# Graph attention and edge message passing for a graph neural network

A Trainium2 kernel in raw Bass, and a series of changes to it. Each change is traced through the code, then its result is given.

The attention phase walks through windows of 25 destination nodes, five windows to a block of 125, and counts each window's edges with one-hot matmuls that accumulate in psC[w % 2]. For every window the first two edge tiles get their source rows in head_n by indirect DMA from scr_eye, the third tile's rows stand in third_n, and any further tiles pass through ring_m and ring_n, which the vector engine fills. The scalar engine copies a finished bank to stage, the sync queue spreads it into cnt, and the exponentiated scores in pr are multiplied by these counts and summed over neighbours. No automatic scheduling is used: counted semaphores such as head_free, window_summed, bank_read and third_ready order the engines, and head_m, head_n and third_n each rotate over HEADS = 3 slots.

## The inputs

The reference program's inputs, by name, type and shape:

~~~text
x: float32 [3125, 128]
src: int32 [100000]
dst: int32 [100000]
L0_gnn_kernel: float32 [128, 128]
L0_gnn_kernel_attention: float32 [256, 1]
L1_gnn_Wm1: float32 [256, 256]
L1_gnn_bm1: float32 [256]
L1_gnn_Wm2: float32 [256, 256]
L1_gnn_bm2: float32 [256]
L1_gnn_Wm3: float32 [256, 128]
L1_gnn_bm3: float32 [128]
L1_gnn_Wn1: float32 [256, 256]
L1_gnn_bn1: float32 [256]
L1_gnn_Wn2: float32 [256, 128]
L1_gnn_bn2: float32 [128]
~~~

## The kernel

This version passes the check below. Parts that the changes do not touch are left out, as marked.

~~~python
import concourse.bass as bass
from concourse import mybir
from contextlib import ExitStack
P = 128
N = 3125
D = 128
H = 256
E = 100000
NBLK, BLK = 25, 125
TILES = 784
QROWS, QTILES = 112, 7
ACT_TILES = 4
REAL_ROWS = E // (QTILES * P)
REST = E - REAL_ROWS * QTILES * P
PAD_DST = N
LOAD_ROWS = ((0, 96), (96, REAL_ROWS))
ROW_PARTS = ((0, 112), (112, BLK))
WIN = 25
SBLK, SW = 5, 625
WM = WIN * SBLK
ROWS_A = 16
NWIN = N // WIN
WPB = BLK // WIN
GATHERED = 2
HEAD = GATHERED + 1
TPT = 2
RING = 4
KEYS = TILES + 6
HEADS = 3
STAGES = 3
ROWS_AT = HEADS + 1
PACK = 1024
PR = 4
BPT = 4
TURNS_A = (NBLK - 1) // BPT
BANK_BLKS = 3
CH = -(-NBLK // BANK_BLKS)
CUT_CH = 5
PROB_CUT = CUT_CH * BANK_BLKS * BLK
BANKS_AT = (0, 0, 0, 0, 1, 1, 1, 2, 2, 2)
PROB_CUTS = ((0, PROB_CUT), (PROB_CUT, N))
WEIGH_AT = (2, 4)
LEAKY_AT = (3, 4)
SHIFT_AT = 2
EXP_AT = 0
LOW_AT = 1
CAP_AT = 4
GT = 4
GE = GT * P
GROUPS = TILES // GT
GW = 42
GWM = 3 * GW
GUN = 4
NPAD = N + 1 + GW
STEPS = (N + GW) // GW + 1
EPS_ALPHA = 1e-07
EPS_LN = 1e-05
SLOPE = 0.2
CLIP = 2.0
# ... lines 60 to 64 left out
ALU = mybir.AluOpType
ACT = mybir.ActivationFunctionType
AX = mybir.AxisListType
def bounded(value, low, high):
    return value.with_bounds(min_val=low, max_val=high)
class Counted:
    def __init__(self, ctx, nc, name):
        self.sem = ctx.enter_context(nc.semaphore(name))
        self.n = 0
# ... lines 74 to 77 left out
def index_tables(nc, src, dst, x, w0, att, T, scr_tile, scr_dst, scr_win, scr_pass, scr_eye, table_b):
    with ExitStack() as ctx:
        def sb(name, shape, dt):
            return ctx.enter_context(nc.sbuf_tensor(name, shape, dt))
        EL = QTILES * P
# ... lines 83 to 115 left out
        KB = 3
        psK = [ctx.enter_context(nc.psum_tensor(f"psK{i}", [P, 512], fp32)) for i in range(KB)]
        psT = [ctx.enter_context(nc.psum_tensor(f"psT{i}", [P, 512], fp32)) for i in range(4)]
        keys_read = ctx.enter_context(nc.semaphore("keys_read"))
        w_in = ctx.enter_context(nc.semaphore("w_in"))
        x_in = ctx.enter_context(nc.semaphore("x_in"))
        k_turned = ctx.enter_context(nc.semaphore("k_turned"))
        k_copied = ctx.enter_context(nc.semaphore("k_copied"))
        ka_done = ctx.enter_context(nc.semaphore("ka_done"))
        wk_ready = ctx.enter_context(nc.semaphore("wk_ready"))
        a1b_ready = ctx.enter_context(nc.semaphore("a1b_ready"))
        x_turned = ctx.enter_context(nc.semaphore("x_turned"))
        x_copied = ctx.enter_context(nc.semaphore("x_copied"))
        h_done = ctx.enter_context(nc.semaphore("h_done"))
        h_copied = ctx.enter_context(nc.semaphore("h_copied"))
        s1_done = ctx.enter_context(nc.semaphore("s1_done"))
        s1_copied = ctx.enter_context(nc.semaphore("s1_copied"))
        iota_done = ctx.enter_context(nc.semaphore("iota_done"))
        dst_edges_in = ctx.enter_context(nc.semaphore("dst_edges_in"))
        src_edges_in = ctx.enter_context(nc.semaphore("src_edges_in"))
        padded = ctx.enter_context(nc.semaphore("padded"))
        keys_ready = ctx.enter_context(nc.semaphore("keys_ready"))
        keys_turned = ctx.enter_context(nc.semaphore("keys_turned"))
        tile_range = ctx.enter_context(nc.semaphore("tile_range"))
        range_out = ctx.enter_context(nc.semaphore("range_out"))
        range_back = ctx.enter_context(nc.semaphore("range_back"))
        dst16_ready = ctx.enter_context(nc.semaphore("dst16_ready"))
        dst16_out = ctx.enter_context(nc.semaphore("dst16_out"))
        windows_ready = ctx.enter_context(nc.semaphore("windows_ready"))
        groups_ready = ctx.enter_context(nc.semaphore("groups_ready"))
        windows_out = ctx.enter_context(nc.semaphore("windows_out"))
        tables_out = ctx.enter_context(nc.semaphore("tables_out"))
        tables_back = ctx.enter_context(nc.semaphore("tables_back"))
        passes_done = ctx.enter_context(nc.semaphore("passes_done"))
        step_done = Counted(ctx, nc, "step_done")
        eye_ready = ctx.enter_context(nc.semaphore("eye_ready"))
        eye_out = ctx.enter_context(nc.semaphore("eye_out"))
        zpad_ready = ctx.enter_context(nc.semaphore("zpad_ready"))
        zpad_out = ctx.enter_context(nc.semaphore("zpad_out"))
        block = ctx.enter_context(nc.Block())
        @block.gpsimd
        def _(pool):
            pool.memset(onesf[:, :], 1.0).then_inc(iota_done, 1)
            pool.wait_ge(iota_done, 1)
            pool.affine_select(out=T.ident[:, :], in_=onesf[:, :], compare_op=ALU.is_equal, fill=0.0, base=0,
                               pattern=[[-1, P]], channel_multiplier=1).then_inc(iota_done, 1)
            pool.memset(ones_n[:, :], 1.0).then_inc(eye_ready, 1)
            pool.wait_ge(eye_ready, 1)
            for k in range(SBLK):
                pool.affine_select(out=eye[:, k, :], in_=ones_n[:, :], compare_op=ALU.is_equal, fill=0.0, base=k * BLK,
                                   pattern=[[-1, SW + 1]], channel_multiplier=1).then_inc(eye_ready, 1)
            for out, pattern, base, mult in ((up1[:, :], [[1, TILES]], 1, 0), (down[:, :], [[-1, TILES]], TILES, 0),
                                             (edge[:, :], [[WIN, 2]], 0, WIN),
                                             (steps[:, :], [[GW, STEPS]], 0, 0)):
                pool.iota(out, pattern, base=base, channel_multiplier=mult,
                          allow_small_or_imprecise_dtypes=True).then_inc(iota_done, 1)
            pool.memset(zpad[:, :], 0.0).then_inc(zpad_ready, 1)
            pool.wait_ge(keys_ready, 2)
            for out, pattern in ((T.iota_n[:, :], [[1, SW + 1]]),
                                 (T.iota_m[:, :, :, :], [[WM, WPB], [1, WM + 1], [0, TPT]]),
                                 (T.iota_h[:, :, :, :], [[WM, WPB], [1, WM + 1], [0, HEAD]])):
                pool.iota(out, pattern, base=0, channel_multiplier=0, allow_small_or_imprecise_dtypes=True)
        @block.sync
        def _(sp):
# ... lines 180 to 195 left out
            sp.wait_ge(range_out, 32)
            sp.dma_start(mmb[:, :, :], scr_tile.rearrange("c (o t) -> o c t", o=1).broadcast_to([P, 2, TILES])).then_inc(range_back, 16)
            for c in range(2):
                sp.dma_start(gmm[:, c, :, :], scr_tile[c, :].rearrange("(q r k) -> q r k", r=2, k=GT)).then_inc(range_back, 16)
            sp.wait_ge(eye_ready, 1 + SBLK)
            for a, z in ROW_PARTS:
                sp.dma_start(scr_eye.rearrange("(k p) n -> p k n", p=BLK)[a:z, :, :], eye[a:z, :, :]).then_inc(eye_out, 16)
            sp.wait_ge(dst16_ready, 1)
            sp.dma_start(scr_dst.rearrange("(q n) -> q n", n=EL), dst16[:, :]).then_inc(dst16_out, 16)
# ... lines 205 to 212 left out
            sp.wait_ge(windows_out, 16)
            sp.dma_start(T.win_tab[0:1, 0:NWIN], scr_win.rearrange("(o n) -> o n", o=1)).then_inc(tables_back, 16)
            sp.wait_ge(tables_out, 32)
            sp.dma_start(base_all[:, :], scr_pass[1:2, :].broadcast_to([P, GROUPS])).then_inc(tables_back, 16)
# ... lines 217 to 222 left out
        def _(dve):
# ... lines 224 to 269 left out
            dve.wait_ge(wk_ready, 2)
            dve.tensor_scalar(a1b[:, :], onesf[:, :], wk[:, D:D + 1], None, ALU.mult).then_inc(a1b_ready, 1)
            dve.wait_ge(keys_read, ACT_TILES)
            step(dve.tensor_copy(T.row_keys[:, 0, :], T.edge_keys[:, 0, :]))
# ... lines 274 to 316 left out
        def _(act):
            act.wait_ge(k_turned, 1)
            act.activation(wT[:, :], psT[0][:, 0:P], ACT.Copy).then_inc(k_copied, 1)
            act.activation(wk[:, 0:D], w_sb[:, :], ACT.Copy).then_inc(wk_ready, 1)
            for b in range(NBLK):
                act.wait_ge(x_turned, b + 1)
                act.activation(xT[:, b * BLK:(b + 1) * BLK], psT[1 + b % 3][:, 0:BLK], ACT.Copy).then_inc(x_copied, 1)
                if b == 3:
                    act.wait_ge(ka_done, 1)
                    act.activation(wk[:, D:D + 2], psT[0][:, 256:258], ACT.Copy).then_inc(wk_ready, 1)
            for k in range(ACT_TILES):
                act.wait_ge(keys_turned, k + 1)
                act.activation(T.edge_keys[:, :, 0:TILES].rearrange("p c (q k) -> p c q k", k=QTILES)[:, :, :, k],
                               psK[k % KB][:, 0:4 * QROWS].rearrange("p (c q) -> p c q", c=4), ACT.Copy).then_inc(keys_read, 1)
            for b in range(NBLK):
                act.wait_ge(h_done, b + 1)
                act.activation(T.hx[:, b + 1, :], psT[b % 4][0:BLK, 0:D + 2], ACT.Copy).then_inc(h_copied, 1)
            for c in range(7):
                n0, n1 = c * 512, min(N, (c + 1) * 512)
                act.wait_ge(s1_done, c + 1)
                act.activation(T.s1r[:, n0:n1], psT[c % 4][:, 0:n1 - n0], ACT.Copy).then_inc(s1_copied, 1)
            act.activation(T.s2_low[:, :], T.hx[:, 1:NBLK + 1, D + 1], ACT.Copy, bias=CLIP, scale=SLOPE)
            act.activation(T.s2_up[:, :], T.hx[:, 1:NBLK + 1, D + 1], ACT.Copy, bias=CLIP)
            act.activation(T.hx[:, :, D:D + 1], onesf[0:BLK, 0:NBLK + 1].rearrange("p (b o) -> p b o", o=1), ACT.Copy)
def attention(nc, T, scr_eye, wm1, bm1, table_a, table_b):
    with ExitStack() as ctx:
        def sb(name, shape, dt):
            return ctx.enter_context(nc.sbuf_tensor(name, shape, dt))
        def sem(name):
            return ctx.enter_context(nc.semaphore(name))
        W2 = D + 1
        SWE, WME = SW + 1, WM + 1
        HALF = SWE // 2
        xn = T.x1
        hx, s1r = T.hx, T.s1r
        cnt = sb("cnt", [P, 2, N], fp32)
        pr = sb("pr", [BLK, PR, N], fp32)
        acc = sb("acc", [BLK, NBLK, W2], fp32)
        head_m = sb("head_m", [P, HEADS, WME, HEAD], bf16)
        head_n = sb("head_n", [P, HEADS, GATHERED, SWE], bf16)
        third_n = sb("third_n", [P, HEADS, SWE], bf16)
        ring_m = sb("ring_m", [P, RING, WME, TPT], bf16)
        ring_n = sb("ring_n", [P, RING, TPT, SWE], bf16)
        block_keys = sb("block_keys", [P, 2, 2 * KEYS], i16)
        row_at = sb("row_at", [P, ROWS_AT, GATHERED], i32)
        caps = sb("caps", [BLK, 2], fp32)
        stage = sb("stage", [P, STAGES, SWE], fp32)
        psC = [ctx.enter_context(nc.psum_tensor(f"psC{i}", [P, 2, 512], fp32)) for i in range(2)]
        psO = [ctx.enter_context(nc.psum_tensor(f"psO{i}", [P, 512], fp32)) for i in range(2)]
        psX = ctx.enter_context(nc.psum_tensor("psX", [P, 512], fp32))
        psD = ctx.enter_context(nc.psum_tensor("psD", [P, 512], fp32))
        banks = [psO[0], psO[1], psX, psD]
        NB = 3
        PAIRS = -(-NBLK // 2)
        DM = 4
        DCUTS = -(-WIN // DM)
# ... lines 373 to 378 left out
        rest = pr[:, 3, NB * 2 * H:2 * NB * 2 * H].rearrange("p (s b h) -> p s b h", s=NB, b=2)
        b_st = cnt[0:BLK, 1, 0:NB * 3 * H].bitcast(bf16).rearrange("p (s b c h) -> p s b c h", s=NB, b=2, c=3)
        w = cnt[:, 1, NB * 3 * H:NB * 3 * H + 2 * H]
        b1 = cnt[:, 1, NB * 3 * H + 2 * H:NB * 3 * H + 3 * H]
        cleared = sem("cleared")
        caps_ready = sem("caps_ready")
        head_ready = sem("head_ready")
        head_free = sem("head_free")
        row_ready = sem("row_ready")
        third_ready = sem("third_ready")
        gathered = [[sem(f"row_in{i}_{k}") for k in range(GATHERED)] for i in range(HEADS)]
        ring_ready = [sem(f"ring_ready{i}") for i in range(TPT)]
        keys_shifted = sem("keys_shifted")
        ring_free = sem("ring_free")
        window_summed = sem("window_summed")
        bank_read = sem("bank_read")
        stage_out = [sem(f"stage_out{i}") for i in range(STAGES)]
        sp_order = sem("sp_order_a")
        pool_order = sem("pool_order_a")
        low_ready = sem("low_ready")
        capped_ready = sem("capped_ready")
# ... lines 400 to 423 left out
        def chunk(c):
            return list(range(c * BANK_BLKS, min(NBLK, (c + 1) * BANK_BLKS)))
        def pair(g):
            return list(range(2 * g, min(NBLK, 2 * g + 2)))
# ... lines 428 to 453 left out
            def body(t, v):
                for u in range(WPB):
                    first, end = tiles(u)
                    head(t, v, u, first)
                    with eng.Fori(first + HEAD, end, TPT) as n:
                        n = bounded(n, HEAD, TILES - 1 + HEAD)
                        now = eng.snap(turn, min_val=1, max_val=10**6)
                        tile(n, now, now & (RING - 1), t, v, u)
                        eng.reg_add(turn, turn, 1)
                    after(t, v, u)
                    if u == 1:
                        load(t, v, 2, 4)
                    if u == 3:
                        load(t, v, 4, 5)
                        load(t, v, 5, 7)
            return body
        @block.sync
        def _(sp):
            for s in range(STAGES):
                sp.sem_inc(stage_out[s], 32)
            def body(t, v):
                for u in range(WPB):
                    w = (v + 1) * WPB + u
                    if u == 0:
                        sp.wait_ge(prob_ready, (t * BPT + v + 2) * 2)
                        sp.sem_inc(sp_order, 1)
                    sp.wait_ge(bank_read, t * (BPT * WPB) + w + 3)
                    sp.sem_inc(sp_order, 1)
                    sp.dma_start(cnt[u * WIN:u * WIN + ROWS_A, (v + 1) % 2, :], stage[0:ROWS_A * SBLK, w % STAGES, 0:SW]).then_inc(stage_out[w % STAGES], 16)
                    sp.dma_start(cnt[u * WIN + ROWS_A:(u + 1) * WIN, (v + 1) % 2, :], stage[ROWS_A * SBLK:WM, w % STAGES, 0:SW]).then_inc(stage_out[w % STAGES], 16)
# ... lines 484 to 502 left out
        def _(pool):
            def clear():
                pool.memset(pr[:, 0, :], 0.0).then_inc(cleared, 1)
                pool.memset(hx[:, 0, :], 0.0).then_inc(cleared, 1)
                pool.memset(acc[:, :, :], 0.0).then_inc(cleared, 1)
                pool.wait_ge(cleared, 3)
                pool.sem_inc(prob_ready, 4)
            def pick():
                pool.memset(ones[:, :], 1.0).then_inc(mask_ready, 1)
                pool.memset(mask[:, :], 1.0).then_inc(mask_ready, 1)
                pool.wait_ge(mask_ready, 2)
                pool.affine_select(out=mask[:, :], in_=mask[:, :], compare_op=ALU.is_ge, fill=0.0, base=0,
                                   pattern=[[-SBLK, WIN]], channel_multiplier=1).then_inc(mask_ready, 1)
                pool.wait_ge(mask_ready, 3)
                pool.affine_select(out=mask[:, :], in_=mask[:, :], compare_op=ALU.is_ge, fill=0.0, base=SBLK - 1,
                                   pattern=[[SBLK, WIN]], channel_multiplier=-1).then_inc(mask_ready, 1)
            regs = [pool.alloc_register(f"pool_win{i}") for i in range(WPB)]
            def rows_of(w, u):
                first = pool.snap(pool.snap(regs[u % WPB], min_val=0, max_val=PACK * TILES) >> 10, min_val=0, max_val=TILES - 1)
                pool.tensor_copy(row_at[:, w % ROWS_AT, :], T.edge_keys[:, 1, bass.ds(first, GATHERED)]).then_inc(row_ready, 1)
            pool.reg_load(regs[0:1], T.win_tab[0:1, 0:1])
            rows_of(0, 0)
            def body(t, v):
                made = t * (BPT * WPB) + (v + 1) * WPB + 1
                pool.reg_load(regs[1:WPB], T.win_tab[0:1, bass.ds(made, WPB - 1)])
                pool.reg_load(regs[0:1], T.win_tab[0:1, bass.ds(made + WPB - 1, 1)])
                for u in range(WPB):
                    w = (v + 1) * WPB + u
                    pool.wait_ge(row_ready, t * (BPT * WPB) + w + 1)
                    pool.wait_ge(head_free, t * (BPT * WPB) + w + 1)
                    pool.sem_inc(pool_order, 1)
                    for s in range(GATHERED):
                        pool.indirect_dma_start(head_n[:, w % HEADS, s, :], None, scr_eye,
                                                bass.IndirectOffsetOnAxis(ap=row_at[:, w % ROWS_AT, s:s + 1], axis=0)).then_inc(gathered[w % HEADS][s], 16)
                    rows_of(w + 1, u + 1)
                    if v == -1 and u == 1:
                        clear()
                    if v == 0 and u == 0:
                        pick()
            blocks(pool, body)
            pool.wait_ge(chunk_done, CH + TURNS_A * 2 * CH)
            pool.wait_ge(spread_ready, 4)
            pool.tensor_tensor(spread, node_inv[:, :].rearrange("p (o w) -> p o w", o=1).broadcast_to([WIN, WIN, NWIN]),
                               T.ident[0:WIN, 0:WIN].rearrange("p (m o) -> p m o", o=1).broadcast_to([WIN, WIN, NWIN]), ALU.mult).then_inc(spread_ready, 1)
            for g in range(PAIRS):
                s, i = g % NB, len(pair(g))
                pool.wait_ge(part_ready[1], g + 1)
                pool.tensor_tensor(rest[:, s, 0:i, :], rest[:, s, 0:i, :], b_st[:, s, 0:i, 1, :], ALU.subtract).then_inc(rest_ready[1], 1)
        @block.tensor
        def _(pe):
# ... lines 553 to 556 left out
            def sum_chunk(t, v, c):
                n = (v // 2) * CH + c
                if c in (0, CUT_CH):
                    pe.wait_ge(prob_ready, (t * BPT + 2 * (v // 2)) * 2 + (5 if c == 0 else 6))
                pe.wait_ge(chunk_added, t * (2 * CH) + n + (1 if t == 0 else 1 + len(banks) - 2))
                bank = banks[n % len(banks)] if t == 0 else psO[n % 2]
# ... lines 563 to 567 left out
                last.then_inc(chunk_done, 1)
            def head(t, v, u, first):
                w = (v + 1) * WPB + u
                bank = psC[w % 2]
                for c in chunks_at(v, u):
                    sum_chunk(t, v, c)
                pe.wait_ge(bank_read, t * (BPT * WPB) + w + 1)
                pe.wait_ge(head_ready, t * (BPT * WPB) + w + 1)
                for s in range(GATHERED):
                    pe.wait_ge(gathered[w % HEADS][s], 16 * (w // HEADS) + 16)
                    for k in range(2):
                        last = pe.matmul(bank[0:WME, k, 0:HALF], head_m[:, w % HEADS, :, s], head_n[:, w % HEADS, s, k * HALF:(k + 1) * HALF],
                                         start=(s == 0), stop=True, skip_group_check=True)
                last.then_inc(head_free, 1)
            def tile(n, now, slot, t, v, u):
                bank = psC[((v + 1) * WPB + u) % 2]
                for s in range(TPT):
                    pe.wait_ge(ring_ready[s], now)
                    for k in range(2):
                        last = pe.matmul(bank[0:WME, k, 0:HALF], ring_m[:, bass.ds(slot, 1), :, s].rearrange("p o m -> p (o m)"),
                                         ring_n[:, bass.ds(slot, 1), s, k * HALF:(k + 1) * HALF].rearrange("p o n -> p (o n)"),
                                         start=False, stop=True, skip_group_check=True)
                last.then_inc(ring_free, 1)
            def after(t, v, u):
                w = (v + 1) * WPB + u
                pe.wait_ge(third_ready, t * (BPT * WPB) + w + 1)
                for k in range(2):
                    last = pe.matmul(psC[w % 2][0:WME, k, 0:HALF], head_m[:, w % HEADS, :, GATHERED], third_n[:, w % HEADS, k * HALF:(k + 1) * HALF],
                                     start=False, stop=True, skip_group_check=True)
                last.then_inc(window_summed, 1)
            blocks(pe, windows(pe, "pe", head, tile, after))
            pe.wait_ge(mask_ready, 4)
            pe.wait_ge(bank_read, NWIN + 2)
            pe.wait_ge(chunk_added, 2 * TURNS_A * CH + len(banks))
            pe.matmul(psD[0:WIN, 0:NWIN], mask[0:WM, :], T.edges_of[0:WM, :], start=True, stop=True).then_inc(nodes_summed, 1)
# ... lines 603 to 625 left out
                    if c == 0:
                        pe.wait_ge(spread_ready, 5)
                    else:
                        pe.wait_ge(edges_read, c)
                    pe.matmul(psD[:, 0:(z - a) * NWIN], ones[:, :], spread[:, a:z, :].rearrange("p m w -> p (m w)"),
                              start=True, stop=True).then_inc(edges_summed, 1)
        @block.scalar
        def _(act):
            act.sem_inc(bank_read, 2)
            def exp(b):
                slot = pr[:, (b + 1) % PR, :]
                act.wait_ge(capped_ready, b + 1)
                act.activation(slot, slot, ACT.Exp, bias=caps[:, 1:2], scale=-1.0).then_inc(exp_ready, 1)
            def body(t, v):
                slot = pr[:, (v + 2) % PR, :]
                b = t * BPT + v + 1
                for u in range(WPB):
                    w = (v + 1) * WPB + u
                    act.wait_ge(window_summed, t * (BPT * WPB) + w + 1 + HEADS)
                    act.wait_ge(stage_out[w % STAGES], 32 * (w // STAGES) + 32)
                    act.activation(stage[0:WME, w % STAGES, :].rearrange("p (k n) -> p k n", k=2), psC[w % 2][0:WME, :, 0:HALF], ACT.Copy,
                                   accum_out=T.edges_of[0:WME, bass.ds(t * (BPT * WPB) + w, 1)]).then_inc(bank_read, 1)
                    if u == EXP_AT and v >= 0:
                        exp(v)
                    if u == LOW_AT:
                        if v >= 0:
                            act.wait_ge(chunk_done, t * (2 * CH) + (v // 2) * CH + CH)
                        else:
                            act.wait_ge(caps_ready, 2)
                        act.activation(slot, s1r[0:BLK, :], ACT.Relu, bias=T.s2_low[:, bass.ds(b, 1)], scale=SLOPE).then_inc(low_ready, 1)
                    if u == CAP_AT:
                        act.wait_ge(leaky_ready, (t * BPT + v + 2) * 2)
                        act.activation(slot, slot, ACT.Relu, bias=caps[:, 0:1], scale=-1.0).then_inc(capped_ready, 1)
            blocks(act, body)
            exp(NBLK - 1)
# ... lines 661 to 689 left out
        def _(dve):
# ... lines 691 to 704 left out
            def leaky(t, v, part):
                cols = slice(*PROB_CUTS[part])
                slot = pr[:, (v + 2) % PR, cols]
                if part == 0:
                    dve.wait_ge(low_ready, t * BPT + v + 2)
                dve.scalar_tensor_tensor(slot, s1r[0:BLK, cols], T.s2_up[:, bass.ds(t * BPT + v + 1, 1)], slot, ALU.add, ALU.max).then_inc(leaky_ready, 1)
            def weigh(t, v, part):
                slot = pr[:, (v + 1) % PR, slice(*PROB_CUTS[part])]
                if part == 0:
                    for s in range(STAGES):
                        stored = ((t * BPT + v + 1) * WPB - 1 - s) // STAGES + 1
                        dve.wait_ge(stage_out[s], 32 * stored + 32)
                    dve.wait_ge(exp_ready, t * BPT + v + 1)
                dve.tensor_tensor(slot, slot, cnt[0:BLK, v % 2, slice(*PROB_CUTS[part])], ALU.mult).then_inc(prob_ready, 1)
            def shift_keys(v):
                dve.tensor_scalar(block_keys[:, (v + 2) % 2, :], block_keys[:, (v + 1) % 2, :], -float(WM * WPB), None, ALU.add).then_inc(keys_shifted, 1)
            def hot_rows(at, n, v, u, tiles):
                keys = block_keys[:, (v + 1) % 2, bass.ds(n + (n & 1) * (KEYS - 1), tiles)].rearrange("p (o s) -> p o s", o=1)
                iota = T.iota_m if tiles == TPT else T.iota_h
                return dve.tensor_tensor(at, iota[:, u, :, :], keys.broadcast_to([P, WME, tiles]), ALU.is_equal)
            def head(t, v, u, first):
                w = (v + 1) * WPB + u
                if u == 0:
                    dve.wait_ge(keys_shifted, t * BPT + v + 2)
                dve.wait_ge(window_summed, t * (BPT * WPB) + w + 1)
                hot_rows(head_m[:, w % HEADS, :, :], first, v, u, HEAD).then_inc(head_ready, 1)
                dve.tensor_scalar(third_n[:, w % HEADS, :], T.iota_n[:, :],
                                  T.edge_keys[:, 1, bass.ds(first + GATHERED, 1)], None, ALU.is_equal).then_inc(third_ready, 1)
            def tile(n, now, slot, t, v, u):
                dve.wait_ge(ring_free, now)
                hot_rows(ring_m[:, bass.ds(slot, 1), :, :].rearrange("p o m s -> p (o m) s"), n, v, u, TPT)
                for s in range(TPT):
                    dve.tensor_scalar(ring_n[:, bass.ds(slot, 1), s, :].rearrange("p o n -> p (o n)"), T.iota_n[:, :],
                                      T.edge_keys[:, 1, bass.ds(n + s, 1)], None, ALU.is_equal).then_inc(ring_ready[s], 1)
            def after(t, v, u):
                if v >= 0 and u in WEIGH_AT:
                    weigh(t, v, WEIGH_AT.index(u))
                if u in LEAKY_AT:
                    leaky(t, v, LEAKY_AT.index(u))
                if u == SHIFT_AT:
                    shift_keys(v)
                summed = (v, u - 1) if u else (v - 1, WPB - 1)
                for c in chunks_at(*summed):
                    add_chunk(t, summed[0], c)
# ... lines 749 to 751 left out
            dve.wait_ge(nodes_summed, 1)
            dve.tensor_scalar(node_has[:, :], psD[0:WIN, 0:NWIN], 1.0, None, ALU.min).then_inc(spread_ready, 1)
            dve.tensor_scalar(node_inv[:, :], psD[0:WIN, 0:NWIN], 1.0, None, ALU.max).then_inc(spread_ready, 1)
            dve.wait_ge(spread_ready, 2)
            dve.reciprocal(node_inv[:, :], node_inv[:, :]).then_inc(spread_ready, 1)
# ... lines 757 to 760 left out
            def sums(c):
# ... lines 762 to 775 left out
                step(last)
                dve.tensor_scalar(den, T.mv[:, blks[0]:blks[-1] + 1, 1], EPS_LN, None, ALU.add).then_inc(var_ready, 1)
            def normalise(c):
                blks = chunk(c)
# ... lines 780 to 803 left out
class Update:
    CB = 4
    def __init__(self, nc, ctx, T, out, ps1, ps2, psA):
        def sb(name, shape, dt):
            return ctx.enter_context(nc.sbuf_tensor(name, shape, dt))
        def sem(name):
            return ctx.enter_context(nc.semaphore(name))
        self.T, self.out = T, out
        self.cuts = [(a * BLK, min(NBLK, a + self.CB) * BLK) for a in range(0, NBLK, self.CB)]
        CW = self.CB * BLK
# ... lines 814 to 833 left out
    def sync(self, sp):
        T = self.T
# ... lines 836 to 841 left out
    def tensor(self, pe):
        T, cuts, psM, psU, psV, msg, u1 = self.T, self.cuts, self.psM, self.psU, self.psV, self.msg, self.u1
        CUTS = len(cuts)
# ... lines 845 to 872 left out
    def scalar(self, act):
        T, cuts = self.T, self.cuts
        CUTS = len(cuts)
        for c in range(CUTS + 2):
            if c < CUTS:
                a, z = cuts[c]
                for m in range(2):
                    n = 2 * c + m
                    act.wait_ge(self.u1_done, n + 1)
                    if m == 0 and c >= 2:
                        act.wait_ge(self.u2_done, cuts[c - 2][1] // BLK)
                    act.activation(self.u1[:, c % 2, m, 0:z - a], self.psU[n % 4][:, 0:z - a], ACT.Relu, bias=T.ba[:, m:m + 1]).then_inc(self.u1_ready, 1)
            if c >= 2:
                a, z = cuts[c - 2]
                act.wait_ge(self.var_ready, c - 1)
                act.activation(T.std[:, a // BLK:z // BLK], T.den[:, a // BLK:z // BLK], ACT.Sqrt).then_inc(self.std_ready, 1)
    def vector(self, dve):
        T, cuts, psM, psV = self.T, self.cuts, self.psM, self.psV
        CUTS = len(cuts)
        def step(ins):
            dve.wait_ge(self.chain.sem, self.chain.inc(ins))
        for c in range(CUTS + 4):
            if c < CUTS:
# ... lines 896 to 899 left out
                if c >= 2:
                    dve.wait_ge(self.msg_ready, c - 1)
                dve.tensor_scalar(self.has[:, c % 2, 0:z - a], T.inv[:, a:z], 0.0, None, ALU.is_gt).then_inc(self.has_ready, 1)
                bs = slice(a // BLK, z // BLK)
                dve.scalar_tensor_tensor(T.x1[:, bs, :], T.x1[:, bs, :], 2.0,
# ... lines 905 to 922 left out
            if 3 <= c <= CUTS + 2:
# ... lines 924 to 935 left out
                step(last)
                dve.tensor_scalar(T.den[:, bs], T.mv[:, bs, 1], EPS_LN, None, ALU.add).then_inc(self.var_ready, 1)
def messages(nc, T, wm2, bm2, table_a, table_b, scr_dst, bm3, wm3, bn1, wn1, wn2, bn2, out):
    with ExitStack() as ctx:
        def sb(name, shape, dt):
            return ctx.enter_context(nc.sbuf_tensor(name, shape, dt))
        def sem(name):
            return ctx.enter_context(nc.semaphore(name))
        BR = 65
# ... lines 945 to 963 left out
        ps1 = [[ctx.enter_context(nc.psum_tensor(f"ps1_{i}{k}", [P, GE], fp32)) for k in range(2)] for i in range(2)]
        ps2 = [ctx.enter_context(nc.psum_tensor(f"ps2_{i}", [P, 2, H], fp32)) for i in range(2)]
        psA = [ctx.enter_context(nc.psum_tensor(f"psA_{i}", [P, 512], fp32)) for i in range(2)]
# ... lines 967 to 995 left out
        LAST = GROUPS - GUN
# ... lines 997 to 1009 left out
        def _(sp):
            sp.dma_start(w[:, :, :], wm2.rearrange("(c f) h -> f c h", c=2)).then_inc(loaded, 16)
            for c in range(2):
                sp.dma_start(bias[:, c, :], bm2.rearrange("(o h) -> o h", o=1).broadcast_to([BR, H])).then_inc(loaded, 16)
            with nc.allow_non_contiguous_dma(reason="biases to partitions"):
                sp.dma_start(T.b3[:, :], bm3.rearrange("(f o) -> f o", o=1), allow_slow_non_contiguous=True).then_inc(later_in, 16)
                sp.dma_start(T.ba[:, :], bn1.rearrange("(c f) -> f c", c=2), allow_slow_non_contiguous=True).then_inc(later_in, 16)
            sp.dma_start(T.w3[:, :, :], wm3.rearrange("(c f) h -> f c h", c=2)).then_inc(later_in, 16)
            sp.dma_start(T.wa[:, :, :], wn1.rearrange("(c f) h -> f c h", c=2)).then_inc(later_in, 16)
            sp.dma_start(T.wb[:, :, :], wn2.rearrange("(c f) h -> f c h", c=2)).then_inc(later_in, 16)
            sp.dma_start(T.bb[:, :], bn2.rearrange("(o h) -> o h", o=1).broadcast_to([P, D])).then_inc(later_in, 16)
            regs = [sp.alloc_register(f"sp_base{u}") for u in range(GUN)]
            def body(n, i, first, last):
                sp.reg_load(regs, T.base_i[0:1, bass.ds(i, GUN)])
                for u in range(GUN):
                    base = sp.snap(regs[u], min_val=0, max_val=N + 1)
                    sp.wait_ge(h1_summed, (n + u) * 2 + 2)
                    sp.sem_inc(sp_order, 1)
                    sp.dma_start(bw[0:GWM, u, :], table_b.rearrange("n (c h) -> (n c) h", c=3)[bass.ds(base * 3, GWM), :]).then_inc(window_in[u], 16)
                    sp.dma_start(dstb[0:GWM, u, :], scr_dst.rearrange("(o e) -> o e", o=1)[:, bass.ds((i + u) * GE, GE)].broadcast_to([GWM, GE])).then_inc(dst_in[u], 16)
            def end(p):
                sp.wait_ge(tables_next, p + 1)
                sp.sem_inc(sp_order, 1)
            sweeps(sp, None, body, end)
            update.sync(sp)
        @block.gpsimd
        def _(pool):
            pool.iota(third_i[:, :], [[0, 1]], base=0, channel_multiplier=1).then_inc(setup_done, 1)
            def release(n, u, k):
                if k == 0:
                    pool.wait_ge(idx_ready, n + u + 1)
                elif k == 1:
                    pool.wait_ge(h1_summed, (n + u) * 2 + 3)
                elif k == 2:
                    pool.wait_ge(agg_summed, n + u - 2)
                else:
                    pool.wait_ge(h2_summed, (n + u) * 2 - 1)
            def body(n, i, first, last):
                for u in range(GUN):
                    for k in range(GT):
                        if k == 0 or not first:
                            release(n, u, k)
                            pool.sem_inc(pool_order, 1)
                        pool.indirect_dma_start(ga[:, u, k, :], None, table_a,
                                                bass.IndirectOffsetOnAxis(ap=idx[:, u, k:k + 1], axis=0)).then_inc(gathered[u][k], 16)
            def end(p):
                pool.wait_ge(tables_next, p + 1)
                pool.sem_inc(pool_order, 1)
            sweeps(pool, None, body, end)
        @block.tensor
        def _(pe):
# ... lines 1061 to 1098 left out
            def aggregate(n, u):
# ... lines 1100 to 1107 left out
                last.then_inc(agg_summed, 1)
            def body(n, i, first, last):
                for u in range(GUN):
                    hidden2(n, u)
                    if not (last and u == GUN - 1):
                        hidden1(n, u + 1)
                    if not (first and u == 0):
                        aggregate(n, u - 1)
                if last:
                    aggregate(n, GUN - 1)
# ... lines 1118 to 1123 left out
        def _(act):
            act.sem_inc(h2_summed, 4)
            act.sem_inc(agg_summed, 2)
            def indices(i, u):
                act.activation(idx[:, u, :], T.edge_keys[:, 2, bass.ds((i + u) * GT, GT)], ACT.Copy).then_inc(idx_ready, 1)
            def high(n, u):
                act.wait_ge(h2_summed, (n + u) * 2 + 2)
                for k in range(2):
                    act.wait_ge(h1_summed, (n + u) * 2 + 2 * GUN + 1 + k)
                    act.activation(h1_hi[:, u % 2, k, :], ps1[u % 2][k][:, :], ACT.Relu).then_inc(hi_ready, 1)
            def part1(n, u, q):
                act.wait_ge(h2_summed, (n + u) * 2 + q + 5)
                act.activation(h2[0][:, u % 2, 2 * q:2 * q + 2, :], ps2[q][:, :, :], ACT.Relu).then_inc(part1_ready, 1)
            def part2(n, u, q):
                act.wait_ge(rest_ready, (n + u) * 2 + q + 3)
                act.activation(h2[1][:, u % 2, 2 * q:2 * q + 2, :], rest1[:, u % 2, 2 * q:2 * q + 2, :], ACT.Copy).then_inc(part2_ready, 1)
            def start(n):
                for u in range(GUN):
                    act.activation(idx[:, u, :], T.edge_keys[:, 2, u * GT:(u + 1) * GT], ACT.Copy).then_inc(idx_ready, 1)
                high(n, 0)
            agg_flat = T.agg[:, :, :].rearrange("p k n -> p (k n)")
            act.activation(agg_flat, T.ident[:, 0:1].broadcast_to([P, 2 * NPAD]), ACT.Copy, scale=0.0).then_inc(agg_cleared, 1)
            def body(n, i, first, last):
                for u in range(GUN):
                    act.wait_ge(agg_summed, n + u + 1)
                    part1(n, u, 0)
                    if not last:
                        indices(i + GUN, u)
                    part1(n, u, 1)
                    if not (last and u == GUN - 1):
                        high(n, u + 1)
                    part2(n, u, 0)
                    part2(n, u, 1)
            def end(p):
                act.wait_ge(tables_next, p + 1)
            sweeps(act, start, body, end)
            update.scalar(act)
        @block.vector
        def _(dve):
# ... lines 1163 to 1168 left out
            dve.tensor_copy(w_hi[:, :, :], w[:, :, :]).then_inc(split_done, 1)
            dve.tensor_scalar(third[:, :], third_i[:, :], 21846.0, None, ALU.mult).then_inc(setup_done, 1)
            dve.wait_ge(split_done, 1)
            dve.tensor_tensor(w_lo[:, :, :], w[:, :, :], w_hi[:, :, :].bitcast(fp32), ALU.subtract).then_inc(split_done, 1)
# ... lines 1173 to 1178 left out
            dve.wait_ge(setup_done, 2)
            dve.tensor_copy(third_i[:, :], third[:, :]).then_inc(setup_done, 1)
            dve.wait_ge(setup_done, 3)
            dve.tensor_single_scalar(third_i[:, :], third_i[:, :], 16, ALU.logical_shift_right).then_inc(setup_done, 1)
            dve.wait_ge(setup_done, 4)
            dve.tensor_copy(third[:, :], third_i[:, :]).then_inc(setup_done, 1)
            dve.wait_ge(setup_done, 5)
            dve.sem_inc(lo_ready, 4)
# ... lines 1187 to 1190 left out
            def one_hots(n, i, u):
# ... lines 1192 to 1195 left out
                dve.tensor_tensor(hot_e[:, s, :, :], T.iota_n[:, 0:GW].rearrange("p (o w) -> p o w", o=1).broadcast_to([P, GT, GW]),
                                  T.edge_keys[:, 3, bass.ds((i + u) * GT, GT)].rearrange("p (t o) -> p t o", o=1).broadcast_to([P, GT, GW]),
                                  ALU.is_equal).then_inc(hot_ready, 1)
            def low(n, u):
                for k in range(2):
# ... lines 1201 to 1211 left out
            def start(n):
                one_hots(n, 0, 0)
                one_hots(n, 0, 1)
                low(n, 0)
            def body(n, i, first, last):
                if not first:
                    dve.reg_mov(before, regs[GUN - 1])
                dve.reg_load(regs, T.base_i[0:1, bass.ds(i, GUN)])
                def sums_at(u):
                    reg = before if u < 0 else regs[u]
                    return T.agg[:, :, bass.ds(dve.snap(reg, min_val=0, max_val=N + 1), GW)]
                def add_sums(u, at):
                    dve.wait_ge(agg_summed, n + u + 3)
                    dve.wait_ge(agg_added, n + u + 2)
                    dve.tensor_tensor(at, psG[u % 2][:, :, :], at, ALU.add).then_inc(agg_added, 1)
                for u in range(GUN):
                    at = sums_at(u - 1) if not (first and u == 0) else None
                    if at is not None:
                        dve.lower_ap(at)
                    rest(n, u, 0)
                    rest(n, u, 1)
                    if not (last and u == GUN - 1):
                        low(n, u + 1)
                    part3(n, u, 0)
                    part3(n, u, 1)
                    if not (last and u >= GUN - 2):
                        one_hots(n, i, u + 2)
                    if at is not None:
                        add_sums(u - 1, at)
                if last:
                    add_sums(GUN - 1, sums_at(GUN - 1))
            def end(p):
                dve.wait_ge(agg_added, (p + 1) * GROUPS + 2)
                dve.tensor_scalar(T.edge_keys[:, 3, 0:TILES], T.edge_keys[:, 3, 0:TILES], -float(GW), None, ALU.add).then_inc(sweep_done, 1)
                dve.tensor_scalar(T.neg_base[:, :], T.neg_base[:, :], -float(GW), None, ALU.add).then_inc(sweep_done, 1)
                dve.tensor_scalar(T.base_row[:, :], T.base_row[:, :], float(GW), float(N + 1), ALU.add, ALU.min).then_inc(sweep_done, 1)
                dve.wait_ge(sweep_done, p * 4 + 3)
# ... lines 1249 to 1257 left out
def gnn_kernel(nc, x, src, dst, w0, att, wm1, bm1, wm2, bm2, wm3, bm3, wn1, bn1, wn2, bn2, out):
    def dram(name, shape, dt):
        return nc.dram_tensor(name, shape, dt, kind="Internal").ap()
# ... lines 1261 to 1267 left out
    with ExitStack() as ctx:
        def sb(name, shape, dt):
            return ctx.enter_context(nc.sbuf_tensor(name, shape, dt))
        T = Tables()
# ... lines 1272 to 1289 left out
        with ExitStack() as early:
            def sb_early(name, shape, dt):
                return early.enter_context(nc.sbuf_tensor(name, shape, dt))
# ... lines 1293 to 1309 left out
_INS = ["x", "src", "dst", "L0_gnn_kernel", "L0_gnn_kernel_attention", "L1_gnn_Wm1", "L1_gnn_bm1", "L1_gnn_Wm2",
        "L1_gnn_bm2", "L1_gnn_Wm3", "L1_gnn_bm3", "L1_gnn_Wn1", "L1_gnn_bn1", "L1_gnn_Wn2", "L1_gnn_bn2"]
def kernel(**inputs):
# ... lines 1313 to 1318 left out
    for name in _INS:
        a = np.ascontiguousarray(inputs[name])
        arrays[f"in_{name}"] = a
        args.append(nc.dram_tensor(f"in_{name}", a.shape, mb.dt.from_np(a.dtype), kind="ExternalInput").ap())
    out = nc.dram_tensor("out_0", (N, D), mb.dt.float32, kind="ExternalOutput").ap()
# ... lines 1324 to 1326 left out
~~~

## The check

Each version is built for the chip and then run in the instruction-level simulator with its race detector on. The run must end, and the outputs must be finite and agree with the reference within bounds. A version can fail by a data race (a PSUM bank conflict among them), a semaphore race, a deadlock, NaN or inf, wrong values, a read of memory that it has not written, or a refusal by the build. The simulator fills memory that was never written with NaN and refuses most reads of bytes that still belong to an earlier tile.

## Change 1, to the kernel above

~~~diff
--- before.py
+++ after.py
@@ -355,6 +355,7 @@
         head_m = sb("head_m", [P, HEADS, WME, HEAD], bf16)
         head_n = sb("head_n", [P, HEADS, GATHERED, SWE], bf16)
         third_n = sb("third_n", [P, HEADS, SWE], bf16)
+        apart = sb("apart", [P, SWE], bf16)
         ring_m = sb("ring_m", [P, RING, WME, TPT], bf16)
         ring_n = sb("ring_n", [P, RING, TPT, SWE], bf16)
         block_keys = sb("block_keys", [P, 2, 2 * KEYS], i16)
@@ -385,6 +386,7 @@
         head_ready = sem("head_ready")
         head_free = sem("head_free")
         row_ready = sem("row_ready")
+        apart_ready = sem("apart_ready")
         third_ready = sem("third_ready")
         gathered = [[sem(f"row_in{i}_{k}") for k in range(GATHERED)] for i in range(HEADS)]
         ring_ready = [sem(f"ring_ready{i}") for i in range(TPT)]
@@ -590,7 +592,7 @@
                 last.then_inc(ring_free, 1)
             def after(t, v, u):
                 w = (v + 1) * WPB + u
-                pe.wait_ge(third_ready, t * (BPT * WPB) + w + 1)
+                pe.wait_ge(third_ready, t * (BPT * WPB) + w + 2)
                 for k in range(2):
                     last = pe.matmul(psC[w % 2][0:WME, k, 0:HALF], head_m[:, w % HEADS, :, GATHERED], third_n[:, w % HEADS, k * HALF:(k + 1) * HALF],
                                      start=False, stop=True, skip_group_check=True)
@@ -632,19 +634,36 @@
         @block.scalar
         def _(act):
             act.sem_inc(bank_read, 2)
+            regs = [act.alloc_register(f"act_win{i}") for i in range(WPB)]
+            def apart_of(u, made):
+                third = act.snap(act.snap(regs[u], min_val=0, max_val=PACK * TILES) >> 10, min_val=0, max_val=TILES - 1) + GATHERED
+                act.wait_ge(third_ready, made + 1)
+                act.activation(apart[:, :], T.iota_n[:, :], ACT.Square, bias=T.edge_keys[:, 1, bass.ds(third, 1)], scale=-1.0).then_inc(apart_ready, 1)
+            def third_hot(w, made):
+                act.wait_ge(apart_ready, made + 1)
+                act.activation(third_n[:, w % HEADS, :], apart[:, :], ACT.Relu, bias=1.0, scale=-1.0).then_inc(third_ready, 1)
             def exp(b):
                 slot = pr[:, (b + 1) % PR, :]
                 act.wait_ge(capped_ready, b + 1)
                 act.activation(slot, slot, ACT.Exp, bias=caps[:, 1:2], scale=-1.0).then_inc(exp_ready, 1)
+            act.reg_load(regs[0:2], T.win_tab[0:1, 0:2])
+            act.sem_inc(third_ready, 1)
+            for w in range(2):
+                apart_of(w, w)
+                third_hot(w, w)
             def body(t, v):
                 slot = pr[:, (v + 2) % PR, :]
                 b = t * BPT + v + 1
+                made = (v + 1) * WPB + 2
+                act.reg_load(regs, T.win_tab[0:1, bass.ds(made, WPB)])
                 for u in range(WPB):
                     w = (v + 1) * WPB + u
+                    apart_of(u, made + u)
                     act.wait_ge(window_summed, t * (BPT * WPB) + w + 1 + HEADS)
                     act.wait_ge(stage_out[w % STAGES], 32 * (w // STAGES) + 32)
                     act.activation(stage[0:WME, w % STAGES, :].rearrange("p (k n) -> p k n", k=2), psC[w % 2][0:WME, :, 0:HALF], ACT.Copy,
                                    accum_out=T.edges_of[0:WME, bass.ds(t * (BPT * WPB) + w, 1)]).then_inc(bank_read, 1)
+                    third_hot(w + 2, made + u)
                     if u == EXP_AT and v >= 0:
                         exp(v)
                     if u == LOW_AT:
@@ -728,8 +747,6 @@
                     dve.wait_ge(keys_shifted, t * BPT + v + 2)
                 dve.wait_ge(window_summed, t * (BPT * WPB) + w + 1)
                 hot_rows(head_m[:, w % HEADS, :, :], first, v, u, HEAD).then_inc(head_ready, 1)
-                dve.tensor_scalar(third_n[:, w % HEADS, :], T.iota_n[:, :],
-                                  T.edge_keys[:, 1, bass.ds(first + GATHERED, 1)], None, ALU.is_equal).then_inc(third_ready, 1)
             def tile(n, now, slot, t, v, u):
                 dve.wait_ge(ring_free, now)
                 hot_rows(ring_m[:, bass.ds(slot, 1), :, :].rearrange("p o m s -> p (o m) s"), n, v, u, TPT)
~~~

The third tile's one-hot rows in third_n move from the vector engine to the scalar engine, which builds them two windows ahead through a new buffer apart. Two things are to be checked: whether third_hot writes a third_n slot only after the matmuls in after have finished with its previous window, and whether third_ready and apart_ready order every write and read of apart without a circular wait.

Slot `w % HEADS` of `third_n` is read by the matmuls in `after` for window w, the last of which increments `window_summed`. Before copying window w's bank out, the scalar engine waits for `window_summed` at w + 1 + HEADS, which is w + 1 finished windows above a head start of 3. Behind that wait `third_hot(w + 2, made + u)` writes slot (w + 2) % 3, last read for window w - 1. Matmuls complete in program order, as the Trainium skill's TensorE page states, so that reader is done. Slots 0 and 1 are filled first, before any reader.

`act.sem_inc(third_ready, 1)` puts `third_ready` at 1. For window m `apart_of` waits for m + 1, so the m earlier reads of `apart` are over; `third_hot` waits for `apart_ready` at m + 1, so `apart` is written. Both waits name instructions earlier on the same queue.

`after` waits for w + 2, which covers `third_hot` for windows 0 to w. From window 2 on, window w's call stands in window w - 2, behind the copy that `head` for window w already awaits through `bank_read` at w + 1, two of which are the scalar engine's own head start; the first two calls stand ahead of the loop. No circle closes.

Verdict: it passes the check.

Result: the version passed the check.

## Change 2, to the kernel above

~~~diff
--- before.py
+++ after.py
@@ -28,7 +28,7 @@
 KEYS = TILES + 6
 HEADS = 3
 STAGES = 3
-ROWS_AT = HEADS + 1
+ROWS_AT = HEADS + 2
 PACK = 1024
 PR = 4
 BPT = 4
@@ -358,7 +358,7 @@
         ring_m = sb("ring_m", [P, RING, WME, TPT], bf16)
         ring_n = sb("ring_n", [P, RING, TPT, SWE], bf16)
         block_keys = sb("block_keys", [P, 2, 2 * KEYS], i16)
-        row_at = sb("row_at", [P, ROWS_AT, GATHERED], i32)
+        row_at = sb("row_at", [P, ROWS_AT, HEAD], i32)
         caps = sb("caps", [BLK, 2], fp32)
         stage = sb("stage", [P, STAGES, SWE], fp32)
         psC = [ctx.enter_context(nc.psum_tensor(f"psC{i}", [P, 2, 512], fp32)) for i in range(2)]
@@ -385,7 +385,7 @@
         head_ready = sem("head_ready")
         head_free = sem("head_free")
         row_ready = sem("row_ready")
-        third_ready = sem("third_ready")
+        third_in = [sem(f"third_in{i}") for i in range(HEADS)]
         gathered = [[sem(f"row_in{i}_{k}") for k in range(GATHERED)] for i in range(HEADS)]
         ring_ready = [sem(f"ring_ready{i}") for i in range(TPT)]
         keys_shifted = sem("keys_shifted")
@@ -519,7 +519,7 @@
             regs = [pool.alloc_register(f"pool_win{i}") for i in range(WPB)]
             def rows_of(w, u):
                 first = pool.snap(pool.snap(regs[u % WPB], min_val=0, max_val=PACK * TILES) >> 10, min_val=0, max_val=TILES - 1)
-                pool.tensor_copy(row_at[:, w % ROWS_AT, :], T.edge_keys[:, 1, bass.ds(first, GATHERED)]).then_inc(row_ready, 1)
+                pool.tensor_copy(row_at[:, w % ROWS_AT, :], T.edge_keys[:, 1, bass.ds(first, HEAD)]).then_inc(row_ready, 1)
             pool.reg_load(regs[0:1], T.win_tab[0:1, 0:1])
             rows_of(0, 0)
             def body(t, v):
@@ -535,6 +535,10 @@
                         pool.indirect_dma_start(head_n[:, w % HEADS, s, :], None, scr_eye,
                                                 bass.IndirectOffsetOnAxis(ap=row_at[:, w % ROWS_AT, s:s + 1], axis=0)).then_inc(gathered[w % HEADS][s], 16)
                     rows_of(w + 1, u + 1)
+                    pool.wait_ge(window_summed, w + 1)
+                    pool.sem_inc(pool_order, 1)
+                    pool.indirect_dma_start(third_n[:, w % HEADS, :], None, scr_eye,
+                                            bass.IndirectOffsetOnAxis(ap=row_at[:, w % ROWS_AT, GATHERED:HEAD], axis=0)).then_inc(third_in[w % HEADS], 16)
                     if v == -1 and u == 1:
                         clear()
                     if v == 0 and u == 0:
@@ -590,7 +594,7 @@
                 last.then_inc(ring_free, 1)
             def after(t, v, u):
                 w = (v + 1) * WPB + u
-                pe.wait_ge(third_ready, t * (BPT * WPB) + w + 1)
+                pe.wait_ge(third_in[w % HEADS], 16 * (w // HEADS) + 16)
                 for k in range(2):
                     last = pe.matmul(psC[w % 2][0:WME, k, 0:HALF], head_m[:, w % HEADS, :, GATHERED], third_n[:, w % HEADS, k * HALF:(k + 1) * HALF],
                                      start=False, stop=True, skip_group_check=True)
@@ -728,8 +732,6 @@
                     dve.wait_ge(keys_shifted, t * BPT + v + 2)
                 dve.wait_ge(window_summed, t * (BPT * WPB) + w + 1)
                 hot_rows(head_m[:, w % HEADS, :, :], first, v, u, HEAD).then_inc(head_ready, 1)
-                dve.tensor_scalar(third_n[:, w % HEADS, :], T.iota_n[:, :],
-                                  T.edge_keys[:, 1, bass.ds(first + GATHERED, 1)], None, ALU.is_equal).then_inc(third_ready, 1)
             def tile(n, now, slot, t, v, u):
                 dve.wait_ge(ring_free, now)
                 hot_rows(ring_m[:, bass.ds(slot, 1), :, :].rearrange("p o m s -> p (o m) s"), n, v, u, TPT)
~~~

The third tile's rows in third_n now come by an indirect DMA from scr_eye, with a third index in row_at, five row_at slots, and the semaphores third_in. Two things are to be checked: whether the window_summed wait keeps the gather off a third_n slot still being read, and whether rows_of overwrites a row_at slot only after the third gather using it has completed.

Slot `w % HEADS` of `third_n` was last read by `after` for window w - 3. The scalar engine's wait for w + 1 + HEADS shows that `window_summed` runs 3 ahead of the finished windows. The new `pool.wait_ge(window_summed, w + 1)` therefore means windows 0 to w - 3 are summed, and the gather into that slot is issued behind it. Each `third_in[w % HEADS]` gains 16 every third window, and `after` waits for `16 * (w // HEADS) + 16`, the full count of its own gather; the next gather on that semaphore comes only after this one was consumed.

In window w, `rows_of(w + 1, u + 1)` writes `row_at` slot (w + 1) % 5, last used by window w - 4. The pool queue has already passed window w - 1's wait for `window_summed` at w, which is windows 0 to w - 4 summed. Window w - 4's `after` had waited for the full 16 of its `third_in` gather, and its `head` for both `gathered` semaphores. All three readers of the indices have completed before the overwrite.

Verdict: it passes the check.

Result: the version passed the check.

## Change 3, on top of change 2

~~~diff
--- before.py
+++ after.py
@@ -28,7 +28,7 @@
 KEYS = TILES + 6
 HEADS = 3
 STAGES = 3
-ROWS_AT = HEADS + 2
+ROWS_AT = HEADS + 1
 PACK = 1024
 PR = 4
 BPT = 4
~~~

ROWS_AT drops from HEADS + 2 to HEADS + 1, so row_at has four slots in rotation instead of five. Two things are to be checked: whether the head_free wait before rows_of covers both head_n gathers that read the slot being overwritten, and whether the third_n gather that read that slot is known to be complete when rows_of writes it.

In window w, `rows_of(w + 1, u + 1)` writes slot (w + 1) % 4, which held window w - 3's indices. Ahead of it stands the wait for `head_free` at w + 1. That wait keeps `head_n` slot w % 3 from being refilled before window w - 3's head matmuls finish, so it means `head` is done for windows 0 to w - 3. Those matmuls waited for the full count on each of their window's `gathered` semaphores, so both `head_n` gathers that read the slot are complete.

The third gather of window w - 3 is awaited only in `after`, which follows `head` on the tensor engine. The pool queue's best proof that an `after` has finished is window w - 1's wait for `window_summed` at w; with the head start of 3 that covers windows 0 to w - 4, one window short.

The first case is w = 3: `rows_of` writes slot 0 for window 4. Window 2's wait asked for 3, the head start alone, so nothing that the pool queue has awaited covers window 0's gather on `third_in[0]`. Issue order on the pool queue does not complete a DMA; the Trainium skill's DMA page gives that role to the completion semaphore. The write to `row_at` races with that gather's index read.

Verdict: it fails with a data race.

Result: the version failed with a data race.

~~~text
RaceCondition: Single-core race (core 0)
WRITE(row_at) without proper synchronization with prior op READ(row_at) that updates third_in0 to 16, but this WRITE only waited on third_in0 >= 0.
Prior Instruction I-1183 :  PL DMACopy out=[dt.bfloat16@third_n_set:[[1878, 128], [1, 626]]] in=[dt.bfloat16@scr_eye_set:[[626, 625], [1, 626]], dt.int32@row_at_set+2:[[12, 128], [1, 1]], R[Pool_last_index_1181]] queue=qPoolDynamic mode=Copy oob_is_err=True cce_op=AluOpType.bypass single_packet=False ant_dge_precooked=False  update:S[third_in0]+=16
Current Instruction I-1250 :  PL TensorCopy out=[dt.int32@row_at_set:[[12, 128], [1, 3]]] in=[dt.float32@edge_keys_set:R[Pool_tmp_1257][[3160, 128], [1, 3]]]  update:S[row_ready]++1
~~~
